# A change to a kernel

A Trainium2 kernel in raw Bass. Each change is traced through the code before it is run; then its result is given, and at the end why.

## The inputs

The reference program's inputs, by name, type and shape:

~~~text
L0_attn_hidden_states: float32 [4, 512, 128]
L0_attn_Wq: float32 [128, 128]
L0_attn_bq: float32 [128]
L0_attn_Wqa: float32 [128, 16]
L0_attn_bqa: float32 [16]
L0_attn_Wk: float32 [128, 128]
L0_attn_bk: float32 [128]
L0_attn_Wka: float32 [128, 16]
L0_attn_bka: float32 [16]
L0_attn_Wt: float32 [128, 128]
L0_attn_bt: float32 [128]
L0_ffn_w_gate: float32 [352, 128]
L0_ffn_w_up: float32 [352, 128]
L0_ffn_w_down: float32 [128, 352]
L0_c: float32 [4, 128]
L0_wmod: float32 [128, 768]
L1_attn_W_in: float32 [2, 512, 128]
L1_attn_conv_w: float32 [2, 256, 4]
L1_attn_conv_b: float32 [2, 256]
L1_attn_W_x: float32 [2, 40, 256]
L1_attn_W_dt: float32 [2, 256, 8]
L1_attn_b_dt: float32 [2, 256]
L1_attn_A_log: float32 [2, 256, 16]
L1_attn_D: float32 [2, 256]
L1_attn_W_out: float32 [2, 128, 256]
L1_ffn_router_w: float32 [8, 128]
L1_ffn_w1: float32 [8, 128, 512]
L1_ffn_b1: float32 [8, 512]
L1_ffn_w2: float32 [8, 512, 128]
L1_ffn_b2: float32 [8, 128]
L1_c: float32 [4, 128]
L1_wmod: float32 [128, 768]
~~~

## The kernel

This version passes the check below. Parts that the changes do not touch are left out, as marked.

~~~python
from contextlib import ExitStack
import numpy as np
import concourse.bass as bass
from concourse import mybir
ALU = mybir.AluOpType
ACT = mybir.ActivationFunctionType
AX = mybir.AxisListType.X
F32 = mybir.dt.float32
BF16 = mybir.dt.bfloat16
U32 = mybir.dt.uint32
P = 128
B, S, D = 4, 512, 128
TB = S // P
NT = B * TB
T = B * S
H = 16
DH = D // H
SCALE = 1.0 / DH ** 0.5
LN_EPS = 1e-5
GATE_MIN = 0.25
FF = 352
QB = 16
QMAX = 6.0
ROUND = 2.0 ** 22
ROUND_LOW = 2.0 ** 22 + 1.0
TIE_DOWN = 1.0 - 2.0 ** -24
L = 2
DI = 2 * D
IC = DI // P
NS = 16
KC = 4
DR = 8
E = 8
HID = 512
HC = HID // P
CAP = max(1, int(S * 2.0 / E) + 1)
V_CT = 0
V_BQ = V_CT + 2 * B
V_BK = V_BQ + 1
V_BQA = V_BK + 1
V_BKA = V_BQA + 1
V_CW = V_BKA + 1
V_CB = V_CW + L * IC * KC
V_BDT = V_CB + L * IC
V_AL = V_BDT + L * IC
V_DV = V_AL + L * IC * NS
NV = V_DV + L * IC
def turns(engine, count):
    yield 0
    with engine.Fori(1, count) as i:
        yield i
def after(engine, semaphore, value):
    if not isinstance(value, int) or value > 0:
        engine.wait_ge(semaphore, value)
class Chain:
    def __init__(self, engine, sem):
        self.engine, self.sem, self.count = engine, sem, 0
    def mark(self, ins):
        ins.then_inc(self.sem, 1)
        self.count += 1
        return self.count
    def need(self, value):
        self.engine.wait_ge(self.sem, value)
    def link(self, ins):
        self.need(self.mark(ins))
def adaln_kernel(nc, x_in, vecs_in, bt_in, b2_in, w_mod_in, w_attn_in, w_ffn_in, w_in_in, w_x_in, w_dt_in,
                 w_out_in, w_router_in, b1_in, w1_in, w2_in, out):
    with ExitStack() as ctx:
        def sb(name, shape, dt=F32):
            return ctx.enter_context(nc.sbuf_tensor(name, shape, dt))
        def sem(name):
            return ctx.enter_context(nc.semaphore(name))
        ps = ctx.enter_context(nc.psum_tensor("ps", [P, 8, 512], F32))
        ident = sb("ident", [P, P])
        ones = sb("ones", [P, P])
        vecs = sb("vecs", [P, NV])
        eps = sb("eps", [P, 1])
        bt_row = sb("bt_row", [1, D])
        w_mod = sb("w_mod", [P, 2, 6 * D])
        w_attn = sb("w_attn", [P, 5, D])
        x_tok = sb("x_tok", [P, NT, D])
        xn = sb("xn", [P, NT, D])
        hT = sb("hT", [P, T])
        silu_c = sb("silu_c", [P, 2 * B])
        mod_cols = sb("mod_cols", [P, 6, B])
        gates = sb("gates", [P, 4, B, D])
        shift_b = sb("shift_b", [P, B, D])
        scale_b = sb("scale_b", [P, B, D])
        stats = sb("stats", [P, NT, 6])
        mv = sb("mv", [P, NT, 2])
        std = sb("std", [P, NT])
        rstd = sb("rstd", [P, NT])
        nmr = sb("nmr", [P, NT])
        tmpA = sb("tmpA", [P, 4096])
        tmpB = sb("tmpB", [P, 4096])
        gate_abs = tmpA[:, 0:4 * B * D].rearrange("p (g b d) -> p g b d", g=4, b=B)
        gate_sign = tmpA[:, 4 * B * D:8 * B * D].rearrange("p (g b d) -> p g b d", g=4, b=B)
        mqT, mkT = tmpA[:, 0:T], tmpA[:, T:2 * T]
        soft = tmpB[:, 0:T].rearrange("p (b s) -> p b s", b=B)
        weighted = tmpB[:, T:T + 512]
        wk_pooled = tmpB[:, T + 512:T + 1024].rearrange("p (b d) -> p b d", b=B)
        wt_pooled = tmpB[:, T + 1024:T + 1536].rearrange("p (b d) -> p b d", b=B)
        bt_gate = sb("bt_gate", [1, B, D])
        sc4 = sb("sc4", [P, 16, B])
        NQW = 6 * D + FF
        w_ffn = sb("w_ffn", [P, NQW])
        q_mag = sb("q_mag", [P, NQW])
        q_amax = sb("q_amax", [P, NQW // QB])
        q_scale = sb("q_scale", [P, 3, NQW // QB])
        q_inv = sb("q_inv", [P, 3, NQW // QB])
        big = sb("big", [P, 2 * IC * T])
        wgT = big[:, 0:2 * FF].rearrange("p (i f) -> p i f", i=2)
        wdT = big[:, 2 * FF:2 * FF + 3 * D].rearrange("p (k d) -> p k d", k=3)
        wd_gated = big[:, 2048:2048 + 3 * B * D].rearrange("p (b k d) -> p b k d", b=B, k=3)
        x4 = big[:, 4096:4096 + 2 * TB * D].rearrange("p (k t d) -> p k t d", k=2, t=TB)
        xqT = big[:, 5120:5120 + 2 * S].rearrange("p (k s) -> p k s", k=2)
        mag_x = big[:, 6144:6144 + TB * D]
        mag_h = big[:, 6656:6656 + 4 * FF].rearrange("p (k f) -> p k f", k=2)
        silu_g = tmpA[:, 0:4 * FF].rearrange("p (h t f) -> p h t f", h=2, t=2)
        hid = tmpB[:, 0:4 * FF].rearrange("p (h t f) -> p h t f", h=2, t=2)
        hqT = tmpB[:, 4 * FF:4 * FF + 12 * P].rearrange("p (h t k n) -> p h t k n", h=2, t=2, k=3)
        KD = [P, P, FF - 2 * P]
        def x_flat(b):
            return x4[:, b % 2, :, :].rearrange("p t d -> p (t d)")
        def hid_flat(pair):
            return hid[:, pair % 2, :, :].rearrange("p t f -> p (t f)")
        w_in = sb("w_in", [P, L, 2 * DI])
        w_x = sb("w_x", [P, L, IC, DR + 2 * NS])
        w_dt = sb("w_dt", [DR, L, DI])
        w_out = sb("w_out", [P, L, IC, D])
        a_neg = sb("a_neg", [P, L, IC, NS])
        uT = tmpA[:].rearrange("p (b i s) -> p b i s", b=B, i=IC)
        zT = tmpB[:].rearrange("p (b i s) -> p b i s", b=B, i=IC)
        dtT = big[:, 0:IC * T].rearrange("p (b i s) -> p b i s", b=B, i=IC)
        dtuT = big[:, IC * T:2 * IC * T].rearrange("p (b i s) -> p b i s", b=B, i=IC)
        SP = S + KC - 1
        XD, DTP = [4, 5], 6
        hs_all = sb("hs_all", [P, 2 * IC * S])
        hs = hs_all[:].rearrange("p (k i s) -> p k i s", k=2, i=IC)
        hc_all = sb("hc_all", [P, 4 * IC * S])
        bc_parts = sb("bc_parts", [96, B, S], BF16)
        bc_mid = hs_all[0:2 * NS, 0:S].bitcast(BF16).rearrange("p (k s) -> p k s", k=2)
        bc_rest = hs_all[0:2 * NS, S:3 * S].rearrange("p (k s) -> p k s", k=2)
        dt_low = hs_all[0:DR, 3 * S:4 * S]
        splus = dtuT
        da = sb("da", [P, 2, IC, S])
        u_pad = hc_all[:, 0:2 * IC * SP].rearrange("p (b i s) -> p b i s", b=2, i=IC)
        hc = hc_all[:].rearrange("p (k i s) -> p k i s", k=4, i=IC)
        row_sel = sb("row_sel", [96, 2 * NS, P], BF16)
        dbu = sb("dbu", [P, 2, IC, S])
        c_row = sb("c_row", [P, 4, S])
        conv = c_row[:].rearrange("p (b i) s -> p b i s", b=2)
        y_sb = sb("y_sb", [P, IC, S])
        h1T = xn[:].rearrange("p t d -> p (t d)")
        DT_AT = [4, 8, 12]
        LAG = 3
        SHARE = [3, 6, 9, 12, 15]
        NORMAL = [n for n in range(NS) if n not in SHARE]
        ROWS_AHEAD, INC_AHEAD, OUT_AT, Y_AT = 3, 3, 5, 2
        DA_BUF = {n: i % 2 for i, n in enumerate(NORMAL)}
        HS_BUF = [n % 3 for n in range(NS - 1)] + [1]
        b_row = w_mod[:, :, 0:S]
        diag_d = shift_b
        hs3 = [hs_all[:, 0:IC * S], hs_all[:, IC * S:2 * IC * S], w_ffn[:, 0:IC * S]]
        YS, DBU, DAP, BB, CB, OUT = 0, 2, 4, 6, 7, 6
        def shares(n):
            return sum(m < n for m in SHARE)
        def normals(n):
            return n - shares(n)
        def rows_before(n):
            return n + sum(m < n + ROWS_AHEAD for m in SHARE)
        ROWS = NS + len(SHARE)
        def since(buf, n):
            return next(d for d in range(1, NS + 1) if buf.get((n - d) % NS) == buf[n])
        HS_SINCE = [since(dict(enumerate(HS_BUF)), n) for n in range(NS)]
        DA_SINCE = {n: since(DA_BUF, n) for n in NORMAL} | {n: since({m: 0 for m in SHARE}, n) for n in SHARE}
        MULT_SINCE = {n: since({m: 0 for m in NORMAL}, n) for n in NORMAL}
        INC_SINCE = {n: since({m: i % 2 for i, m in enumerate(SHARE)}, n) for n in SHARE}
        BE = B * E
        SLOTS = CAP - 1
        w_router = sb("w_router", [P, E])
        w1 = tmpA[:].rearrange("p (e h) -> p e h", e=E)
        w2 = tmpB[:].rearrange("p (e c d) -> p e c d", e=E, c=HC)
        b1 = sb("b1", [P, E * HC])
        s_tok = w_attn[:, 0, :].rearrange("p (t e) -> p t e", t=NT)
        s_perm = w_attn[:, 1, :].rearrange("p (t b e) -> p t b e", t=TB, b=B)
        s_red = sb("s_red", [P, 2, NT])
        s_be = dbu[0:BE, 0, 0, :]
        s_left = dbu[0:BE, 0, 1, :]
        top8 = sb("top8", [BE, 8])
        top_at = sb("top_at", [BE, 8], U32)
        last_at = sb("last_at", [BE, 1])
        token_no = dbu[0:BE, 1, 0, :]
        chosen = dbu[0:BE, 1, 1, :]
        slot_be = hs_all[0:BE, 0:S]
        slot_rows = hs_all[0:BE, S:S + S // 2].bitcast(BF16)
        gate_rest = hs_all[0:BE, 2 * S:3 * S]
        gate_mid = hs_all[0:BE, 3 * S:3 * S + S // 2].bitcast(BF16)
        gate_parts = bc_parts[:, 0, :]
        end_w = hc_all[0:2 * BE, 0:S]
        end_rhs = q_mag[0:2 * BE, 0:B * D].rearrange("p (b d) -> p b d", b=B)
        own_batch = sb("own_batch", [BE, B])
        slot_tok = w_attn[:, 2, :].rearrange("p (t n) -> p t n", t=TB)
        last_tok = w_attn[:, 3, :].rearrange("p (t n) -> p t n", t=TB)
        slot_no = sb("slot_no", [P, P])
        slot_of = sb("slot_of", [P, 1])
        pick = big[:, 0:2 * TB * P].rearrange("p (k t n) -> p k t n", k=2, t=TB)
        place = big[:, 1024:1024 + 2 * S].rearrange("p (k s) -> p k s", k=2)
        xn_b = big[:, 2048:2048 + TB * D].rearrange("p (t d) -> p t d", t=TB)
        xg = big[:, 2560:2560 + 2 * P].rearrange("p (k n) -> p k n", k=2)
        gelu = big[:, 3072:3072 + HC * P].rearrange("p (c n) -> p c n", c=HC)
        y_slots = big[:, 3584:3584 + 2 * D].rearrange("p (k d) -> p k d", k=2)
        xl = big[:, 4096:4096 + BE].rearrange("p (b e) -> p b e", b=B)
        hl = big[:, 4128:4128 + BE * HC].rearrange("p (f b) -> p f b", b=B)
        yl = big[:, 4256:4256 + BE].rearrange("p (b e) -> p b e", b=B)
        gated_sum = big[:, 4608:4608 + S].rearrange("p (t d) -> p t d", t=TB)
        gate_rows = big[:, 5632:5632 + S]
        mod_b = sb("mod_b", [P, 2])
        ACC, SLOT, GATE, XG, HH, YY, XL, HL = range(8)
        ld_vec, ld_mod, ld_x, ld_attn, ld_bt = sem("ld_vec"), sem("ld_mod"), sem("ld_x"), sem("ld_attn"), sem("ld_bt")
        consts = sem("consts")
        c_ready = sem("c_ready")
        mod_mm = sem("mod_mm")
        mod_raw = sem("mod_raw")
        mod_abs = sem("mod_abs")
        mod_done = sem("mod_done")
        stat_ready, std_ready, xn_ready = sem("stat_ready"), sem("std_ready"), sem("xn_ready")
        norm_tr, hT_ready = sem("norm_tr"), sem("hT_ready")
        a_mq, a_mqT, a_mk, a_mkT = (sem(n) for n in ("a_mq", "a_mqT", "a_mk", "a_mkT"))
        a_score, a_bias, a_exp_s, a_pooled = (sem(n) for n in ("a_score", "a_bias", "a_exp_s", "a_pooled"))
        a_out, a_x = sem("a_out"), sem("a_x")
        ld_ffn = sem("ld_ffn")
        nmr_ready = sem("nmr_ready")
        q_x, q_h = ({n: sem(f"{n}_{of}") for n in ("q_scale", "q_divided", "q_mag", "q_rounded", "q_done")}
                    for of in ("x", "h"))
        f_wtr, f_wT, f_wd, f_xn, f_h = (sem(n) for n in ("f_wtr", "f_wT", "f_wd", "f_xn", "f_h"))
        f_tr, f_xqT, f_gu, f_silu, f_hid = (sem(n) for n in ("f_tr", "f_xqT", "f_gu", "f_silu", "f_hid"))
        f_htr, f_hqT, f_down, f_x = (sem(n) for n in ("f_htr", "f_hqT", "f_down", "f_x"))
        ld_mamba = sem("ld_mamba")
        a_exp, a_ready = sem("a_exp"), sem("a_ready")
        LN = ["m_in", "m_u0", "m_z", "m_conv", "m_u", "m_xd", "m_dtl", "m_hi", "m_r1", "m_mid", "m_lo", "m_dtp",
              "m_abs", "m_pos", "m_ln", "m_dt", "m_dtu"]
        sems = [{n: sem(f"{n}_{l}") for n in LN} for l in range(L)]
        c_bb, c_cb, c_bs, c_inc, c_da, c_cs, c_bm, c_scan, c_hc, c_sum, c_y, c_out, c_h = (sem(n) for n in (
            "c_bb", "c_cb", "c_bs", "c_inc", "c_da", "c_cs", "c_bm", "c_scan", "c_hc", "c_sum", "c_y", "c_out", "c_h"))
        pad_ready, decay_zero, diag_ready = sem("pad_ready"), sem("decay_zero"), sem("diag_ready")
        m_back, m_x = sem("m_back"), sem("m_x")
        ld_moe = sem("ld_moe")
        ld_w = sem("ld_w")
        e_rt, e_sh, e_exp, e_s, e_str = (sem(n) for n in ("e_rt", "e_sh", "e_exp", "e_s", "e_str"))
        e_slot, e_slot_tr, e_slot_tok, e_gate, e_hi, e_rest, e_mid, e_lo, e_end = (sem(n) for n in (
            "e_slot", "e_slot_tr", "e_slot_tok", "e_gate", "e_hi", "e_rest", "e_mid", "e_lo", "e_end"))
        last_pe, last_act, l_b1, l_yT, l_end = (sem(n) for n in ("last_pe", "last_act", "l_b1", "l_yT", "l_end"))
        e_gate_rows = sem("e_gate_rows")
        e_batch, e_pick, e_gather, e_xg, e_rows, e_place, e_h, e_g, e_y, e_ye, e_scatter, e_sum, e_drain, e_x = (
            sem(n) for n in ("e_batch", "e_pick", "e_gather", "e_xg", "e_rows", "e_place", "e_h", "e_g", "e_y", "e_ye",
                             "e_scatter", "e_sum", "e_drain", "e_x"))
        dve_chain, pool_chain = sem("dve_chain"), sem("pool_chain")
        stored = sem("stored")
        block = ctx.enter_context(nc.Block())
        def vec(col, n=1):
            return vecs[:, col:col + n]
        @block.sync
        def _(sp):
            sp.dma_start(vecs[:], vecs_in).then_inc(ld_vec, 16)
            sp.dma_start(w_mod[:], w_mod_in).then_inc(ld_mod, 16)
            sp.dma_start(x_tok[:], x_in).then_inc(ld_x, 16)
            sp.dma_start(w_attn[:], w_attn_in).then_inc(ld_attn, 16)
            sp.dma_start(bt_row[:], bt_in).then_inc(ld_bt, 16)
            sp.dma_start(w_ffn[:], w_ffn_in).then_inc(ld_ffn, 16)
            for dst, src in ((w_in, w_in_in), (w_x, w_x_in), (w_dt, w_dt_in), (w_out, w_out_in)):
                sp.dma_start(dst[:], src).then_inc(ld_mamba, 16)
            sp.wait_ge(f_wtr, 1)
            for dst, src in ((w_router[:], w_router_in), (b1[:], b1_in), (end_rhs[0:BE], b2_in)):
                sp.dma_start(dst, src).then_inc(ld_moe, 16)
            sp.wait_ge(c_y, L * B)
            for half in range(2):
                es = slice(half * E // 2, (half + 1) * E // 2)
                sp.dma_start(w1[:, es, :], w1_in[:, es, :]).then_inc(ld_w, 16)
                sp.dma_start(w2[:, es, :, :], w2_in[:, es, :, :]).then_inc(ld_w, 16)
            for b in range(B):
                sp.wait_ge(e_x, b + 1)
                sp.dma_start(out[:, b * TB:(b + 1) * TB, :], x_tok[:, b * TB:(b + 1) * TB, :]).then_inc(stored, 16)
            sp.wait_ge(stored, 16 * B)
        @block.gpsimd
        def _(pool):
            chain = Chain(pool, pool_chain)
            nc.gpsimd.memset(ones[:], 1.0).then_inc(consts, 1)
            nc.gpsimd.memset(eps[:], LN_EPS).then_inc(consts, 1)
            pool.wait_ge(consts, 2)
            nc.gpsimd.affine_select(out=ident[:], in_=ones[:], compare_op=ALU.is_equal, fill=0.0, base=0,
                                    pattern=[[-1, P]], channel_multiplier=1).then_inc(consts, 1)
            nc.gpsimd.iota(slot_no[:], pattern=[[1, P]], base=1, channel_multiplier=0, allow_small_or_imprecise_dtypes=True)
            nc.gpsimd.iota(slot_of[:], pattern=[[0, 1]], base=1, channel_multiplier=1, allow_small_or_imprecise_dtypes=True)
            nc.gpsimd.memset(row_sel[:], 0.0).then_inc(consts, 1)
            for part in range(3):
                pool.wait_ge(consts, 4 + part)
                nc.gpsimd.affine_select(out=row_sel[:], in_=row_sel[:], compare_op=ALU.not_equal, fill=1.0,
                                        base=-2 * NS * part, pattern=[[-1, 2 * NS], [0, P]],
                                        channel_multiplier=1).then_inc(consts, 1)
            def blocks(ap):
                return ap.rearrange("p (n q) -> p n q", q=QB)
            def divide(q, k, buf, slot):
                n = buf.shape[1] // QB
                pool.wait_ge(q["q_scale"], k + 1)
                nc.gpsimd.tensor_tensor(blocks(buf), blocks(buf), q_inv[:, slot, 0:n].unsqueeze(2).to_broadcast([P, n, QB]),
                                        ALU.mult).then_inc(q["q_divided"], 1)
            def rescale(q, k, buf, mag, slot):
                n = buf.shape[1] // QB
                pool.wait_ge(q["q_rounded"], k + 1)
                nc.gpsimd.tensor_tensor(blocks(buf), blocks(mag), q_scale[:, slot, 0:n].unsqueeze(2).to_broadcast([P, n, QB]),
                                        ALU.mult).then_inc(q["q_done"], 1)
            def modulate_x(b):
                pool.wait_ge(f_xn, b + 1)
                chain.link(nc.gpsimd.tensor_tensor(x4[:, b % 2, :, :], x4[:, b % 2, :, :],
                                                   scale_b[:, b, :].unsqueeze(1).to_broadcast([P, TB, D]), ALU.mult))
                nc.gpsimd.tensor_tensor(x4[:, b % 2, :, :], x4[:, b % 2, :, :],
                                        shift_b[:, b, :].unsqueeze(1).to_broadcast([P, TB, D]), ALU.add).then_inc(f_h, 1)
# ... lines 319 to 345 left out
            for l in range(L):
                q = sems[l]
                def dt_times_u(b):
                    pool.wait_ge(q["m_dt"], b + 1)
                    nc.gpsimd.tensor_tensor(dtuT[:, b, :, :], dtT[:, b, :, :], uT[:, b, :, :], ALU.mult).then_inc(q["m_dtu"], 1)
                dt_times_u(0)
                def rows_ready(b, n):
                    pool.wait_ge(c_bs, len(SHARE) * (l * B + b) + shares(n) + 1)
                    pool.wait_ge(q["m_dtu"], b + 1)
                    after(pool, c_scan, NS * (l * B + b) + n - INC_SINCE[n] + 1)
                def increments(b, n):
                    k = shares(n) % 2
                    nc.gpsimd.tensor_tensor(dbu[:, k, :, :], dtuT[:, b, :, :],
                                            b_row[:, k, :].unsqueeze(1).to_broadcast([P, IC, S]),
                                            ALU.mult).then_inc(c_inc, 1)
                for b in turns(pool, B):
                    for n in range(NS):
                        at = NS * (l * B + b) + n
                        if n + INC_AHEAD in SHARE:
                            rows_ready(b, n + INC_AHEAD)
                        pool.wait_ge(c_cs, at + 1)
                        after(pool, c_sum, at - 3)
                        pool.wait_ge(c_scan, at + 1)
                        nc.gpsimd.tensor_tensor(hc[:, n % 4, :, :], hs3[HS_BUF[n]].rearrange("p (i s) -> p i s", i=IC),
                                                c_row[:, n % 4, :].unsqueeze(1).to_broadcast([P, IC, S]),
                                                ALU.mult).then_inc(c_hc, 1)
                        if n + INC_AHEAD in SHARE:
                            increments(b, n + INC_AHEAD)
                        if isinstance(b, int) and n in DT_AT:
# ... lines 375 to 383 left out
        def _(act):
# ... lines 385 to 391 left out
            def magnitudes(q, k, buf, mag):
                act.wait_ge(q["q_divided"], k + 1)
                nc.scalar.activation(mag, buf, ACT.Abs, scale=ROUND).then_inc(q["q_mag"], 1)
# ... lines 395 to 419 left out
            def normalise_x(b):
                act.wait_ge(nmr_ready, 1)
                after(act, f_tr, b - 1)
                for j in range(TB):
                    t = b * TB + j
                    ins = nc.scalar.activation(x4[:, b % 2, j, :], x_tok[:, t, :], ACT.Identity, bias=nmr[:, t:t + 1],
                                               scale=rstd[:, t:t + 1])
                ins.then_inc(f_xn, 1)
            def evacuate_x(b):
                act.wait_ge(f_tr, b + 1)
                after(act, f_gu, 2 * (b - 1))
                nc.scalar.copy(xqT[:, b % 2, :], ps[:, 0, :]).then_inc(f_xqT, 1)
            def evacuate_hidden(pair):
                act.wait_ge(f_htr, pair + 1)
                after(act, f_down, pair - 1)
                src = ps[:, 5:7, 0:3 * P].rearrange("p t (k n) -> p t k n", k=3)
                nc.scalar.copy(hqT[:, pair % 2, :, 0:2, :], src[:, :, 0:2, :])
                nc.scalar.copy(hqT[0:KD[2], pair % 2, :, 2, :], src[0:KD[2], :, 2, :]).then_inc(f_hqT, 1)
# ... lines 438 to 465 left out
            for l in range(L):
# ... lines 467 to 510 left out
                def softplus_log(b):
                    act.wait_ge(q["m_abs"], b + 1)
                    nc.scalar.activation(splus[:, b, :, :], splus[:, b, :, :], ACT.Exp, scale=-1.0).then_inc(q["m_ln"], 1)
                    act.wait_ge(q["m_ln"], 2 * b + 1)
                    nc.scalar.activation(splus[:, b, :, :], splus[:, b, :, :], ACT.Ln, bias=1.0).then_inc(q["m_ln"], 1)
# ... lines 516 to 518 left out
                def store_h(b):
                    act.wait_ge(c_out, l * B + b)
                    cols = slice((b - 1) * S, b * S) if isinstance(b, int) else bass.ds((b - 1) * S, S)
                    nc.scalar.copy(h1T[:, cols], ps[:, OUT, :]).then_inc(c_h, 1)
                for b in turns(act, B):
                    for n in range(NS):
# ... lines 525 to 529 left out
                        act.wait_ge(c_cb, ROWS * (l * B + b) + rows_before(n) + 1)
                        nc.scalar.copy(c_row[:, n % 4, :], ps[:, CB, :]).then_inc(c_cs, 1)
                        for i in range(IC):
                            decay = ps[:, DAP + i, 1:S] if n in SHARE else da[:, DA_BUF[n], i, 1:S]
                            ins = nc.scalar.activation(decay, dtT[:, b, i, 1:S], ACT.Exp, scale=a_neg[:, l, i, n:n + 1])
                        ins.then_inc(c_da, 1)
                        if n + ROWS_AHEAD in SHARE:
                            m = n + ROWS_AHEAD
                            act.wait_ge(c_cb, ROWS * (l * B + b) + rows_before(n) + 2)
                            after(act, c_scan, at + ROWS_AHEAD - INC_SINCE[m] + 1)
                            nc.scalar.copy(b_row[:, shares(m) % 2, :], ps[:, CB, :]).then_inc(c_bs, 1)
                        if n == OUT_AT + 1 and not isinstance(b, int):
                            store_h(b)
                        if isinstance(b, int) and n + 2 in DT_AT:
# ... lines 544 to 566 left out
            def expert_gelu(at, e):
                act.wait_ge(e_h, at + 1)
                after(act, e_y, at)
                for c in range(HC):
                    ins = nc.scalar.activation(gelu[:, c, :], ps[:, HH, c * P:(c + 1) * P], ACT.Gelu,
                                               bias=b1[:, e * HC + c:e * HC + c + 1])
                ins.then_inc(e_g, 1)
            def slot_outputs(at, e):
                act.wait_ge(e_y, at + 1)
                after(act, e_scatter, at - 1)
                nc.scalar.copy(y_slots[:, e % 2, :], ps[:, YY, 0:D]).then_inc(e_ye, 1)
# ... lines 578 to 599 left out
        def _(pe):
# ... lines 601 to 616 left out
            def project(bank, sem_, lhsT, rhs):
                nc.tensor.matmul(ps[:, bank, :], lhsT, rhs, start=True, stop=True).then_inc(sem_, 1)
# ... lines 619 to 626 left out
            pe.wait_ge(ld_attn, 16)
            for b in range(B):
                pe.wait_ge(hT_ready, b + 1)
                project(4 + b, a_mq, w_attn[:, 0, :], hT[:, b * S:(b + 1) * S])
            for b in range(B):
                project(b, a_mk, w_attn[:, 2, :], hT[:, b * S:(b + 1) * S])
            for b in range(B):
                pe.wait_ge(a_mqT, b + 1)
                project(4 + b, a_score, w_attn[:, 1, :], mqT[:, b * S:(b + 1) * S])
            for b in range(B):
                pe.wait_ge(a_pooled, b + 1)
                pe.wait_ge(a_mkT, b + 1)
                pe.wait_ge(a_exp_s, b + 1)
                project(4 + b, a_score, wk_pooled[:, b, :], mkT[:, b * S:(b + 1) * S])
            for b in range(B):
                pe.wait_ge(a_pooled, B + b + 1)
                for j in range(TB):
                    nc.tensor.matmul(ps[:, b, j * P:(j + 1) * P], mqT[:, (b * TB + j) * P:(b * TB + j + 1) * P],
                                     wt_pooled[:, b, :], start=True, stop=False)
                    mm = nc.tensor.matmul(ps[:, b, j * P:(j + 1) * P], ones[0:1, :], bt_gate[:, b, :],
                                          start=False, stop=True)
                mm.then_inc(a_out, 1)
            pe.wait_ge(q_x["q_done"], 1)
            pe.wait_ge(a_x, B)
            for i in range(2):
                for k, n in enumerate(KD):
                    nc.tensor.transpose(ps[:, i, k * P:k * P + n], w_ffn[0:n, (3 * i + k) * D:(3 * i + k + 1) * D],
                                        ident[0:n, 0:n])
            for k, n in enumerate(KD):
                mm = nc.tensor.transpose(ps[0:n, 2, k * P:(k + 1) * P], w_ffn[:, 6 * D + k * P:6 * D + k * P + n], ident[:])
            mm.then_inc(f_wtr, 1)
            def transpose_x(b):
                pe.wait_ge(q_x["q_done"], b + 2)
                after(pe, f_xqT, b)
                pe.wait_ge(f_wT, 3)
                for j in range(TB):
                    mm = nc.tensor.transpose(ps[:, 0, j * P:(j + 1) * P], x4[:, b % 2, j, :], ident[:])
                mm.then_inc(f_tr, 1)
            def gate_and_up(pair):
                b, h = divmod(pair, 2)
                pe.wait_ge(f_xqT, b + 1)
                after(pe, f_silu, pair)
                after(pe, f_hid, pair)
                for i in range(2):
                    for j in range(2):
                        mm = nc.tensor.matmul(ps[:, 1 + 2 * i + j, 0:FF], xqT[:, b % 2, (2 * h + j) * P:(2 * h + j + 1) * P],
                                              wgT[:, i, :], start=True, stop=True)
                mm.then_inc(f_gu, 1)
            def transpose_hidden(pair):
                pe.wait_ge(q_h["q_done"], pair + 1)
                after(pe, f_hqT, pair)
                for j in range(2):
                    for k, n in enumerate(KD):
                        mm = nc.tensor.transpose(ps[0:n, 5 + j, k * P:(k + 1) * P], hid[:, pair % 2, j, k * P:k * P + n],
                                                 ident[:])
                mm.then_inc(f_htr, 1)
            def down(pair):
                pe.wait_ge(f_hqT, pair + 1)
                pe.wait_ge(f_wd, B)
                after(pe, f_x, pair)
                for j in range(2):
                    for k, n in enumerate(KD):
                        mm = nc.tensor.matmul(ps[:, 7, j * P:(j + 1) * P], hqT[0:n, pair % 2, j, k, :],
                                              wd_gated[0:n, pair // 2, k, :], start=(k == 0), stop=(k == 2))
                mm.then_inc(f_down, 1)
            transpose_x(0)
            gate_and_up(0)
            for pair in range(2 * B):
                if pair + 1 < 2 * B:
                    gate_and_up(pair + 1)
                if pair >= 2:
                    down(pair - 2)
                if pair:
                    transpose_hidden(pair - 1)
                if pair % 2 == 0 and pair // 2 + 1 < B:
                    transpose_x(pair // 2 + 1)
            down(2 * B - 2)
            transpose_hidden(2 * B - 1)
            down(2 * B - 1)
            for b in range(B):
                pe.wait_ge(xn_ready, NT + TB * (b + 1))
                pe.wait_ge(f_x, 2 * B)
                for j in range(TB):
                    mm = nc.tensor.transpose(ps[:, b, j * P:(j + 1) * P], xn[:, b * TB + j, :], ident[:])
                mm.then_inc(norm_tr, 1)
            pe.wait_ge(ld_mamba, 64)
            pe.wait_ge(hT_ready, 2 * B)
            pe.wait_ge(consts, 7)
            for l in range(L):
                q = sems[l]
                src = [hT, h1T][l]
                def project_in(b, half):
                    if l:
                        pe.wait_ge(c_h, b + 1)
                    after(pe, q[["m_u0", "m_z"][half]], [2, 1][half] * b)
                    for i in range(IC):
                        mm = nc.tensor.matmul(ps[:, 2 * half + i, :], w_in[:, l, (2 * half + i) * P:(2 * half + i + 1) * P],
                                              src[:, b * S:(b + 1) * S], start=True, stop=True)
                    mm.then_inc(q["m_in"], 1)
                project_in(0, 0)
                for b in range(B + 2):
                    if b >= 2:
                        pe.wait_ge(q["m_dtl"], b - 1)
                        after(pe, q["m_abs"], b - 2)
                        for i in range(IC):
                            mm = nc.tensor.matmul(ps[:, DTP + i, :], w_dt[:, l, i * P:(i + 1) * P], dt_low,
                                                  start=True, stop=True)
                        mm.then_inc(q["m_dtp"], 1)
                    if b < B:
                        project_in(b, 1)
                    if b + 1 < B:
                        project_in(b + 1, 0)
                    if 0 < b <= B:
                        pe.wait_ge(q["m_u"], IC * b)
                        after(pe, q["m_r1"], b - 2)
                        after(pe, q["m_dtl"], b - 2)
                        for i in range(IC):
                            mm = nc.tensor.matmul(ps[0:DR + 2 * NS, XD[(b - 1) % 2], :], w_x[:, l, i, :], uT[:, b - 1, i, :],
                                                  start=(i == 0), stop=(i == IC - 1))
                        mm.then_inc(q["m_xd"], 1)
                pe.wait_ge(q["m_abs"], B)
                pe.wait_ge(q["m_lo"], B)
                def add_skip(b):
                    for i in range(IC):
                        nc.tensor.matmul(ps[:, YS + i, :], diag_d[:, l * IC + i, :], uT[:, b, i, :], start=True, stop=False)
                def add_state(at, n):
                    pe.wait_ge(c_hc, at + 1)
                    for i in range(IC):
                        mm = nc.tensor.matmul(ps[:, YS + i, :], ident[:], hc[:, n % 4, i, :], start=False,
                                              stop=(n == NS - 1))
                    mm.then_inc(c_sum, 1)
                def project_out(b):
                    for i in range(IC):
                        mm = nc.tensor.matmul(ps[:, OUT, :], w_out[:, l, i, :], y_sb[:, i, :], start=(i == 0),
                                              stop=(i == IC - 1 and l == 0))
                    if l:
                        cols = slice(b * S, (b + 1) * S) if isinstance(b, int) else bass.ds(b * S, S)
                        mm = nc.tensor.matmul(ps[:, OUT, :], ident[:], hT[:, cols], start=False, stop=True)
                    mm.then_inc(c_out, 1)
                pe.wait_ge(diag_ready, 1)
                for b in turns(pe, B):
                    for n in range(NS):
                        at = NS * (l * B + b) + n
                        if n in NORMAL:
                            after(pe, c_bm, len(NORMAL) * (l * B + b) + normals(n))
                            if n == OUT_AT + 2:
                                after(pe, c_h, l * B + b)
                            nc.tensor.matmul(ps[:, BB, :], row_sel[:, n, :], bc_parts[:, b, :], start=True,
                                             stop=True).then_inc(c_bb, 1)
                        if (n - 1) % NS + ROWS_AHEAD in SHARE:
                            after(pe, c_bs, len(SHARE) * (l * B + b) + shares(n - 1 + ROWS_AHEAD) + 1)
                        else:
                            after(pe, c_cs, at)
                        nc.tensor.matmul(ps[:, CB, :], row_sel[:, NS + n, :], bc_parts[:, b, :], start=True,
                                         stop=True).then_inc(c_cb, 1)
                        if n == LAG:
                            after(pe, c_y, l * B + b)
                            add_skip(b)
                        if n >= LAG:
                            add_state(at - LAG, n - LAG)
                        elif not isinstance(b, int):
                            add_state(at - LAG, NS + n - LAG)
                        if n + ROWS_AHEAD in SHARE:
                            pe.wait_ge(c_cs, at + 1)
                            nc.tensor.matmul(ps[:, CB, :], row_sel[:, n + ROWS_AHEAD, :], bc_parts[:, b, :], start=True,
                                             stop=True).then_inc(c_cb, 1)
                        if n == OUT_AT and not isinstance(b, int):
                            pe.wait_ge(c_y, l * B + b)
                            pe.wait_ge(c_bm, len(NORMAL) * (l * B + b) + normals(n + 1))
                            project_out(b - 1)
                for n in range(NS - LAG, NS):
                    add_state(NS * (l * B + B - 1) + n, n)
                pe.wait_ge(c_y, l * B + B)
                project_out(B - 1)
            pe.wait_ge(c_h, L * B)
            for b in range(B):
                for j in range(TB):
                    mm = nc.tensor.transpose(ps[:, b, j * P:(j + 1) * P], h1T[:, (b * TB + j) * P:(b * TB + j + 1) * P],
                                             ident[:])
                mm.then_inc(m_back, 1)
            for b in range(B):
                pe.wait_ge(xn_ready, 2 * NT + TB * (b + 1))
                pe.wait_ge(m_x, B)
                for j in range(TB):
                    mm = nc.tensor.transpose(ps[:, b, j * P:(j + 1) * P], xn[:, b * TB + j, :], ident[:])
                mm.then_inc(norm_tr, 1)
            pe.wait_ge(hT_ready, 3 * B)
            pe.wait_ge(ld_moe, 48)
            for t in range(NT):
                mm = nc.tensor.matmul(ps[:, 4, t * E:(t + 1) * E], hT[:, t * P:(t + 1) * P], w_router[:], start=True, stop=True)
            mm.then_inc(e_rt, 1)
            pe.wait_ge(e_s, 1)
            for c in range(TB):
                mm = nc.tensor.transpose(ps[0:BE, 5, c * P:(c + 1) * P],
                                         s_perm[:, c, :, :].rearrange("p b e -> p (b e)"), ident[:])
            mm.then_inc(e_str, 1)
            pe.wait_ge(e_slot, 1)
            for c in range(TB):
                mm = nc.tensor.transpose(ps[:, YY, c * BE:(c + 1) * BE], slot_be[:, c * P:(c + 1) * P], ident[0:BE, 0:BE])
            mm.then_inc(e_slot_tr, 1)
            pe.wait_ge(e_slot_tok, 2)
            for b in range(B):
                for c in range(TB):
                    mm = nc.tensor.matmul(ps[:, XL, b * E:(b + 1) * E], xn[:, b * TB + c, :],
                                          last_tok[:, c, b * E:(b + 1) * E], start=(c == 0), stop=(c == TB - 1))
            mm.then_inc(last_pe, 1)
            def gather(b, at, e):
                pe.wait_ge(e_pick, at + 1)
                pe.wait_ge(e_batch, b + 1)
                after(pe, e_xg, at)
                for c in range(TB):
                    mm = nc.tensor.matmul(ps[:, XG, 0:P], xn_b[:, c, :], pick[:, e % 2, c, :], start=(c == 0),
                                          stop=(c == TB - 1))
                mm.then_inc(e_gather, 1)
            def rows(at, e):
                after(pe, e_place, at)
                nc.tensor.matmul(ps[:, SLOT, :], row_sel[0:BE, bass.ds(at, 1), :].rearrange("p r n -> p (r n)"), slot_rows,
                                 start=True, stop=True)
                nc.tensor.matmul(ps[:, GATE, :], row_sel[:, bass.ds(at, 1), :].rearrange("p r n -> p (r n)"), gate_parts,
                                 start=True, stop=True).then_inc(e_rows, 1)
            def hidden(at, e):
                pe.wait_ge(e_xg, at + 1)
                after(pe, e_g, at)
                for c in range(HC):
                    mm = nc.tensor.matmul(ps[:, HH, c * P:(c + 1) * P], w1[:, e, c * P:(c + 1) * P], xg[:, e % 2, :],
                                          start=True, stop=True)
                mm.then_inc(e_h, 1)
            def outputs(at, e):
                pe.wait_ge(e_g, at + 1)
                after(pe, e_ye, at)
                for c in range(HC):
                    mm = nc.tensor.matmul(ps[:, YY, 0:D], gelu[:, c, :], w2[:, e, c, :], start=(c == 0), stop=(c == HC - 1))
                mm.then_inc(e_y, 1)
            def scatter(b, at, e):
                pe.wait_ge(e_ye, at + 1)
                pe.wait_ge(e_place, at + 1)
                if e == 0:
                    after(pe, e_drain, b)
                for j in range(TB):
                    mm = nc.tensor.matmul(ps[:, ACC, j * P:(j + 1) * P], place[:, e % 2, j * P:(j + 1) * P],
                                          y_slots[:, e % 2, :], start=(e == 0 and j == 0), stop=False)
                mm.then_inc(e_scatter, 1)
                if e == E - 1:
                    pe.wait_ge(e_end, 1)
                    pe.wait_ge(l_end, 1)
                    for j in range(TB):
                        mm = nc.tensor.matmul(ps[:, ACC, j * P:(j + 1) * P], end_w[:, j * P:(j + 1) * P],
                                              end_rhs[:, b, :], start=False, stop=(j == TB - 1))
                    mm.then_inc(e_sum, 1)
            def last_hidden(experts):
                pe.wait_ge(last_act, 1)
                for e in experts:
                    for c in range(HC):
                        mm = nc.tensor.matmul(ps[:, HL, (e * HC + c) * B:(e * HC + c + 1) * B], w1[:, e, c * P:(c + 1) * P],
                                              xl[:, :, e], start=True, stop=True)
                mm.then_inc(last_pe, 1)
            def last_outputs(experts):
                pe.wait_ge(last_act, 2)
                for e in experts:
                    for c in range(HC):
                        mm = nc.tensor.matmul(ps[:, XL, e * B:(e + 1) * B], w2[:, e, c, :], hl[:, e * HC + c, :],
                                              start=(c == 0), stop=(c == HC - 1))
                mm.then_inc(last_pe, 1)
            pe.wait_ge(ld_w, 16 * 4)
            for b in turns(pe, B):
                for e in range(E):
                    at = E * b + e
                    first = isinstance(b, int)
                    if first and e == 0:
                        gather(b, at, e)
                        pe.wait_ge(e_hi, 2)
                        pe.wait_ge(e_lo, 1)
                        rows(at, e)
                        continue
                    hidden(at - 1, (e - 1) % E)
                    if e >= 2:
                        scatter(b, at - 2, e - 2)
                    elif not first:
                        scatter(b - 1, at - 2, E + e - 2)
                    gather(b, at, e)
                    if first and e == 1:
                        last_hidden(range(E // 2))
                    outputs(at - 1, (e - 1) % E)
                    rows(at, e)
                    if first and e == 2:
                        last_hidden(range(E // 2, E))
                    if first and e == 4:
                        last_outputs(range(E // 2))
                    if first and e == 5:
                        last_outputs(range(E // 2, E))
                    if first and e == 7:
                        pe.wait_ge(l_yT, 1)
                        nc.tensor.transpose(ps[0:BE, HL, 0:P], yl.rearrange("p b e -> p (b e)"),
                                            ident[:]).then_inc(last_pe, 1)
            hidden(B * E - 1, E - 1)
            scatter(B - 1, B * E - 2, E - 2)
            outputs(B * E - 1, E - 1)
            scatter(B - 1, B * E - 1, E - 1)
        @block.vector
        def _(dve):
            v = nc.vector
            chain = Chain(dve, dve_chain)
            def layer_norm_stats():
                for t in range(NT):
                    m = chain.mark(v.bn_stats(stats[:, t, :], x_tok[:, t, :]))
                for t in range(NT):
                    chain.need(m - NT + 1 + t)
                    v.bn_aggr(mv[:, t, :], stats[:, t, :]).then_inc(stat_ready, 1)
            def normalise(turn):
                dve.wait_ge(std_ready, turn)
                chain.link(v.reciprocal(rstd[:], std[:]))
                for t in range(NT):
                    v.tensor_scalar(xn[:, t, :], x_tok[:, t, :], mv[:, t, 0:1], rstd[:, t:t + 1], ALU.subtract,
                                    ALU.mult).then_inc(xn_ready, 1)
            def scales(q, buf, slot):
                n = buf.shape[1] // QB
                chain.link(v.tensor_reduce(q_amax[:, 0:n], buf.rearrange("p (n q) -> p n q", q=QB), AX, ALU.max,
                                           apply_absolute_value=True))
                chain.link(v.tensor_scalar(q_scale[:, slot, 0:n], q_amax[:, 0:n], 1.0 / QMAX, 1e-12, ALU.mult, ALU.max))
                chain.link(v.reciprocal(q_inv[:, slot, 0:n], q_scale[:, slot, 0:n]))
                v.tensor_scalar(q_inv[:, slot, 0:n], q_inv[:, slot, 0:n], TIE_DOWN, None, ALU.mult).then_inc(q["q_scale"], 1)
            def round_fp4(q, k, buf, mag):
                dve.wait_ge(q["q_divided"], k + 1)
                dve.wait_ge(q["q_mag"], k + 1)
                chain.link(v.scalar_tensor_tensor(buf, mag, ROUND_LOW, buf, ALU.max, ALU.add))
                v.scalar_tensor_tensor(mag, mag, ROUND_LOW, buf, ALU.max, ALU.subtract).then_inc(q["q_rounded"], 1)
# ... lines 953 to 1019 left out
            def scales_x(b):
                dve.wait_ge(f_h, b + 1)
                dve.wait_ge(q_x["q_done"], b + 1)
                scales(q_x, x_flat(b), 0)
            def add_down(pair):
                dve.wait_ge(f_down, pair + 1)
                xh = x_tok[:, 2 * pair:2 * pair + 2, :]
                v.tensor_tensor(xh, xh, ps[:, 7, 0:2 * P].rearrange("p (t d) -> p t d", t=2), ALU.add).then_inc(f_x, 1)
# ... lines 1028 to 1053 left out
            for l in range(L):
# ... lines 1055 to 1092 left out
                def softplus(b):
                    dve.wait_ge(q["m_ln"], 2 * b + 2)
                    dve.wait_ge(q["m_pos"], b + 1)
                    v.tensor_tensor(dtT[:, b, :, :], dtT[:, b, :, :], splus[:, b, :, :], ALU.add).then_inc(q["m_dt"], 1)
                softplus(0)
                v.memset(ps[:, DAP:DAP + IC, 0:1], 0.0).then_inc(decay_zero, 1)
                def gate_y(b):
                    dve.wait_ge(c_sum, NS * (l * B + b))
                    v.tensor_tensor(y_sb[:], ps[:, YS:YS + IC, :], zT[:, b - 1, :, :], ALU.mult).then_inc(c_y, 1)
                for b in turns(dve, B):
                    for n in range(NS):
                        at = NS * (l * B + b) + n
                        if n in NORMAL:
                            if n == 0:
                                dve.wait_ge(q["m_dtu"], b + 1)
                            dve.wait_ge(c_bb, len(NORMAL) * (l * B + b) + normals(n) + 1)
                            after(dve, c_scan, at - MULT_SINCE[n] + 1)
                            v.tensor_tensor(ps[:, DBU:DBU + IC, :], dtuT[:, b, :, :],
                                            ps[:, BB, :].unsqueeze(1).to_broadcast([P, IC, S]),
                                            ALU.mult).then_inc(c_bm, 1)
                        if n == Y_AT and not isinstance(b, int):
                            gate_y(b)
                        dve.wait_ge(c_da, at + 1)
                        after(dve, c_hc, at - HS_SINCE[n] + 1)
                        if n in NORMAL:
                            dve.wait_ge(c_bm, len(NORMAL) * (l * B + b) + normals(n) + 1)
                            decay = da[:, DA_BUF[n], :, :].rearrange("p i s -> p (i s)")
                            step = ps[:, DBU:DBU + IC, :].rearrange("p i s -> p (i s)")
                        else:
                            dve.wait_ge(c_inc, len(SHARE) * (l * B + b) + shares(n) + 1)
                            decay = ps[:, DAP:DAP + IC, :].rearrange("p i s -> p (i s)")
                            step = dbu[:, shares(n) % 2, :, :].rearrange("p i s -> p (i s)")
                        v.tensor_tensor_scan(hs3[HS_BUF[n]], decay, step, 0.0, ALU.mult, ALU.add).then_inc(c_scan, 1)
# ... lines 1126 to 1173 left out
            def load_batch(b):
                after(dve, e_gather, E * b)
                after(dve, e_xg, E * b)
                v.tensor_copy(xn_b, xn[:, bass.ds(b * TB, TB), :])
                v.tensor_copy(mod_b[:], mod_cols[:, 4:6, bass.ds(b, 1)].rearrange("p i b -> p (i b)")).then_inc(e_batch, 1)
            def add_batch(b):
                dve.wait_ge(e_sum, b)
                v.tensor_tensor(gated_sum, ps[:, ACC, :].rearrange("p (t d) -> p t d", t=TB),
                                gates[:, 3, bass.ds(b - 1, 1), :].to_broadcast([P, TB, D]), ALU.mult).then_inc(e_drain, 1)
                dve.wait_ge(e_drain, b)
                xb = x_tok[:, bass.ds((b - 1) * TB, TB), :]
                v.tensor_tensor(xb, xb, gated_sum, ALU.add).then_inc(e_x, 1)
            def one_hot_rows(at, e):
                dve.wait_ge(e_rows, at + 1)
                dve.wait_ge(e_gate_rows, at + 1)
                after(dve, e_scatter, at - 1)
                v.scalar_tensor_tensor(place[:, e % 2, :], ps[:, SLOT, :], slot_of[:, 0:1], gate_rows, ALU.is_equal,
                                       ALU.mult).then_inc(e_place, 1)
# ... lines 1192 to 1257 left out
def kernel(**inputs):
    import concourse.bacc as bacc
    from concourse.bass_utils import run_bass_kernel_spmd
    nc = bacc.Bacc("TRN2", target_bir_lowering=False, num_devices=1)
    arrays = {n: np.ascontiguousarray(a) for n, a in _layout(inputs).items()}
    args = {n: nc.dram_tensor(n, a.shape, mybir.dt.from_np(a.dtype), kind="ExternalInput").ap()
            for n, a in arrays.items()}
    out = nc.dram_tensor("out", (P, NT, D), F32, kind="ExternalOutput").ap()
    adaln_kernel(nc, *args.values(), out)
    r = run_bass_kernel_spmd(nc, [arrays], core_ids=[0])
    return r.results[0]["out"].transpose(1, 0, 2).reshape(B, S, D)
~~~

## The check

Each version is built for the chip and then run in the instruction-level simulator with its race detector on. The run must end, and the outputs must be finite and agree with the reference within bounds. A version can fail by a data race, a semaphore race, a deadlock, NaN or inf, wrong values, a read of memory that it has not written, or a refusal by the build. The simulator fills memory that was never written with NaN and refuses most reads of bytes that still belong to an earlier tile. The race detector takes semaphore waits and drains, with what follows from them, as order. Queue order serves between TensorE's matmuls and transposes, except in the row-tile case below; on another engine it does not order a compute instruction's write after an earlier compute instruction's read, whatever the distance. It also counts as data races, when nothing orders them, two engines on one PSUM bank and 32-partition quadrant, reads included; two matmuls from different row tiles of one tiling mode into one bank and quadrant; and two Pool instructions in which different Q7 cores both read or both write the same 16 partitions, the cores being counted from each operand's start partition. A wait on an engine's compute instruction covers its earlier compute instructions. Most reads of SBUF or PSUM bytes last written under another tensor's name are refused, padding included.

## Change 1, to the kernel above

~~~diff
--- before.py
+++ after.py
@@ -154,7 +154,7 @@
         h1T = xn[:].rearrange("p t d -> p (t d)")
         DT_AT = [4, 8, 12]
         LAG = 3
-        SHARE = [3, 6, 9, 12, 15]
+        SHARE = []
         NORMAL = [n for n in range(NS) if n not in SHARE]
         ROWS_AHEAD, INC_AHEAD, OUT_AT, Y_AT = 3, 3, 5, 2
         DA_BUF = {n: i % 2 for i, n in enumerate(NORMAL)}
@@ -162,7 +162,7 @@
         b_row = w_mod[:, :, 0:S]
         diag_d = shift_b
         hs3 = [hs_all[:, 0:IC * S], hs_all[:, IC * S:2 * IC * S], w_ffn[:, 0:IC * S]]
-        YS, DBU, DAP, BB, CB, OUT = 0, 2, 4, 6, 7, 6
+        YS, DBU, DAP, BB, CB, OUT = 0, 2, 4, 6, 7, 5
         def shares(n):
             return sum(m < n for m in SHARE)
         def normals(n):
@@ -769,8 +769,6 @@
                         at = NS * (l * B + b) + n
                         if n in NORMAL:
                             after(pe, c_bm, len(NORMAL) * (l * B + b) + normals(n))
-                            if n == OUT_AT + 2:
-                                after(pe, c_h, l * B + b)
                             nc.tensor.matmul(ps[:, BB, :], row_sel[:, n, :], bc_parts[:, b, :], start=True,
                                              stop=True).then_inc(c_bb, 1)
                         if (n - 1) % NS + ROWS_AHEAD in SHARE:
@@ -792,7 +790,6 @@
                                              stop=True).then_inc(c_cb, 1)
                         if n == OUT_AT and not isinstance(b, int):
                             pe.wait_ge(c_y, l * B + b)
-                            pe.wait_ge(c_bm, len(NORMAL) * (l * B + b) + normals(n + 1))
                             project_out(b - 1)
                 for n in range(NS - LAG, NS):
                     add_state(NS * (l * B + B - 1) + n, n)
~~~

### Trace

1. The hunks, in order.
 - `SHARE = []`: `NORMAL` becomes 0..15, `DA_BUF[n]` becomes n % 2, `ROWS` drops from 21 to 16, and `rows_before(n)` becomes n. The `SHARE` branches on PE, ACT, Pool and DVE (`c_bs`, `c_inc`, `b_row`, decay in banks 4-5) vanish.
 - `OUT` moves from bank 6 to bank 5, which is also `DAP+1` and `XD[1]`.
 - PE loses its `c_h` wait at n = 7, before the BB matmul.
 - PE loses its `c_bm` wait before `project_out(b - 1)`.

2. Do the tables survive an empty list? `since` over `DA_BUF` gives 2 for every n, including n = 0 (14 has buffer 0). `MULT_SINCE` is 1 throughout. `INC_SINCE` and the second part of `DA_SINCE` are empty dictionaries, so `next` never runs on an absent match there. `HS_SINCE` is unchanged: 4 at n = 0, 2 at n = 1 and 15. In the printed lines `INC_SINCE` is indexed only under a `SHARE` test or in `rows_ready`, which is no longer called.

3. Counts of `c_cb`. PE now issues one CB matmul per n, since `n + ROWS_AHEAD in SHARE` is false. ACT waits 16(lB+b)+n+1, which is at+1: 1 at at = 0, 25 at at = 24, 128 at at = 127. Before overwriting bank 7, PE runs `after(pe, c_cs, at)`, so copy at-1 has finished. The counts agree.

4. Counts of `c_bm` and `c_bb`. PE waits `c_bm` >= at; DVE waits `c_bb` >= at+1, then `c_scan` >= at, then writes DBU in banks 2-3. The scan waits `c_bm` >= at+1. At n = 3, formerly shared: multiplication 3 waits for scan 2, and scan 3 for multiplication 3. Each wait points backwards, so no cycle arises. The multiplication has one PSUM input (BB) and an fp32 output, and the scan takes `da` from SBUF and DBU from PSUM, legal by the Trainium skill's PSUM page, which allows VectorE one PSUM tensor input.

5. Can ACT overwrite `da[:, n % 2]` too early? ACT's lines before the `c_cb` wait are left out, but the printed chain suffices: `c_cb` at+1 follows PE's `c_bm` >= at, and multiplication at-1 follows DVE's `c_scan` >= at-1, covering scan at-2. Both buffers already served n = 0 and n = 1, so column 0 gains no new kind of reader.

6. Are `c_row` and `hc` reused safely? CB at n follows `add_state(at-4)`, issued earlier after `c_hc` >= at-3; this covers Pool's read of the same `c_row` slot. Pool itself waits `c_sum` >= at-3 before writing `hc[:, n % 4]`. DVE waits `c_hc` through `HS_SINCE` before replacing a state. At n = 0 it still waits `m_dtu` >= b+1, so losing `rows_ready` costs it no producer.

7. Does bank 5 clash with the leading memset `ps[:, DAP:DAP+IC, 0:1]`? In each layer DVE issues it before the turns. The first `project_out` waits `c_y` >= lB+1, incremented by a later DVE instruction, which covers the memset. Its zeros are overwritten, but no decay now reads banks 4-5. In layer 1 the memset follows `softplus(0)`, which waits on layer 1's `m_ln` from ACT, after ACT's layer 0 work, including the last `store_h`.

8. Does bank 5 clash with `XD[1]`? In layer 0 the projection's consumers finish before the scans: PE waits `m_dtl`, then `m_abs` and `m_lo` >= B. In layer 1 PE writes bank 5 first at loop b = 2; earlier in that trip `project_in(3, 0)` waits `c_h` >= 4, meaning all four layer 0 copies are done. Closed by `pe.wait_ge(c_h, b + 1)`.

9. Can a new `project_out` overwrite bank 5 under an older `store_h`? ACT copies at n = 6, then increments `c_cs` at n = 7. PE's next output product comes at n = 5 of the following turn, after `c_cs` >= at there. The final product follows n = 15's wait, at least 63 in layer 0. The removed `c_h` wait protected BB in bank 6, no longer shared. The removed `c_bm` wait protected the same bank.

10. Is `y_sb` still safe? `project_out` waits `c_y`; the next `gate_y` waits for `c_sum` increments that PE makes after that product, so reading precedes overwriting. At n = 2 `gate_y` needs state 15, which PE adds at its own n = 2, before its n = 5 wait on `c_y`. There is no deadlock.

11. After the layers, PE waits `c_h` >= 8 before the transposes, so banks 4 and 5 are free for the router. Later uses of `dbu` lie partly in left-out lines; nothing printed waits on `c_inc` outside the removed branches. The riskiest access is ACT's bank 5 read against PE's next write, closed by the `c_cs` wait. The forecast is a pass.

Verdict before the run: it passes the check (chance of passing: 91 in 100).

### Result

The version passed the check. It also gave the right result on a Trainium2 chip.

## Why change 1 passed

A near version failed with a data race:

~~~text
PsumBankConflict: PSUM bank conflict (core 0): Activation READ(ps) and the earlier DVE READ(ps) both use PSUM bank 6, partitions 0-31, and nothing orders them: the earlier instruction is DVE instruction #387 and engine Activation is only synchronized with DVE instructions through #385.
Prior Instruction I-4419 : DVE TensorTensor wait:S[c_scan]>=R[DVE_tmp_4406] out=[dt.float32@ps_set+1024:[[4096, 128], [1, 1024]]] in=[dt.float32@big_set:R[DVE_tmp_4350][[8192, 128], [1, 1024]], dt.float32@ps_set+3072:[[4096, 128], [0, 2], [1, 512]]] op=AluOpType.mult  update:S[c_bm]++1
[cut]
~~~

From that version to this one:

~~~diff
--- before.py
+++ after.py
@@ -163,5 +163,5 @@
         diag_d = shift_b
         hs3 = [hs_all[:, 0:IC * S], hs_all[:, IC * S:2 * IC * S], w_ffn[:, 0:IC * S]]
-        YS, DBU, DAP, BB, CB, OUT = 0, 2, 4, 6, 7, 6
+        YS, DBU, DAP, BB, CB, OUT = 0, 2, 4, 6, 7, 5
         def shares(n):
             return sum(m < n for m in SHARE)
@@ -770,6 +770,4 @@
                         if n in NORMAL:
                             after(pe, c_bm, len(NORMAL) * (l * B + b) + normals(n))
-                            if n == OUT_AT + 2:
-                                after(pe, c_h, l * B + b)
                             nc.tensor.matmul(ps[:, BB, :], row_sel[:, n, :], bc_parts[:, b, :], start=True,
                                              stop=True).then_inc(c_bb, 1)
@@ -793,5 +791,4 @@
                         if n == OUT_AT and not isinstance(b, int):
                             pe.wait_ge(c_y, l * B + b)
-                            pe.wait_ge(c_bm, len(NORMAL) * (l * B + b) + normals(n + 1))
                             project_out(b - 1)
                 for n in range(NS - LAG, NS):
~~~

In the changed version the product in `OUT` has bank 5 to itself while the scans run. With `SHARE = []` no decay uses bank 5, so the remaining parties are PE's `project_out` and ACT's `store_h`. The copy waits on `c_out`. PE's next product follows `after(pe, c_cs, at)`, which covers ACT's earlier copy.

The near version kept `OUT` at 6, which is also `BB`. There `if n == OUT_AT + 2:` waits for `c_h` only at n = 7. While 6 was in `SHARE`, n = 6 had no BB matmul, so 7 was the first one after the product. With the empty list n = 6 is normal. PE then issues `nc.tensor.matmul(ps[:, BB, :], row_sel[:, n, :], ...)` after the product without waiting for the copy, and DVE multiplies from bank 6 while ACT may read it.

The message names that bank: DVE #387 reads `ps_set+3072`, 3072 / 512 = 6, and ACT is ordered only through #385. It does not print n; n = 6 is likely. By the code, PE could also overwrite the product before the copy (not run separately).

The deciding rule, stated in the message and the PSUM page of the Trainium skill, is that two engines on one bank and quadrant need an order, reads included. `OUT` = 5 removes the sharing.

The trace in hindsight. The forecast was right. Step 9 decided it: the `c_h` wait protected only bank 6, and bank 5 is reused after `c_cs`. Steps 7 and 8 closed the other users of bank 5 within the layers.

Recounted: `c_cb` 1, 25 and 128; `c_cs` at least 63 at the last n of layer 0; `HS_SINCE` 4, 2 and 2; `c_h` 4 in `project_in(3, 0)`.

Step 7 relies on the last `store_h` of layer 0, whose call is in left-out lines; step 5 leaves some ACT waits unseen, and step 11 some `dbu` uses. The passing run leaves no failure there in the simulator. The chip gave the right result, separately.

To carry over. When a change alters which loop steps use a PSUM bank, recheck any wait pinned to a fixed step: another engine's access may now come before it. If the result is moved to another bank instead, check every user of that bank, reads included.
